# Modulated layer norm, causal attention and a top-4 mixture of experts

A Trainium2 kernel in raw Bass, and a series of changes to it. Each change is traced through the code, then its result is given.

The kernel runs its phases over 2048 tokens one after another: modulation with projection, attention, routing, experts and a weighted combine. The first phase walks four chunks of 512 tokens; `tensor` transposes and projects, `scalar` modulates and adds biases, `gpsimd` and `vector` take part in the rotary embedding, and `sync` moves data. Attention takes 16 heads as eight pairs held alternately in two stacks, each with its own `q_st` and `k_st`; while one pair is scored, the maxima of the next pair are computed as `ITEMS` woven into the same `timeline`. Each engine runs its own program, and counting semaphores such as `s_pj`, `s_s`, `s_red` and `s_mod` order every exchange of a buffer between them.

## The inputs

The reference program's inputs, by name, type and shape:

~~~text
L0_attn_x: float32 [1, 2048, 512]
L0_attn_Wqkv_w: float32 [1536, 512]
L0_attn_Wqkv_b: float32 [1536]
L0_ffn_gate_w: float32 [32, 512]
L0_ffn_Wg: float32 [32, 512, 192]
L0_ffn_Wu: float32 [32, 512, 192]
L0_ffn_Wd: float32 [32, 192, 512]
L0_ffn_cWg: float32 [16, 512, 128]
L0_ffn_cWu: float32 [16, 512, 128]
L0_ffn_cWd: float32 [16, 128, 512]
L0_c: float32 [1, 512]
L0_wmod: float32 [512, 3072]
~~~

## The kernel

This version passes the check below. Parts that the changes do not touch are left out, as marked.

~~~python
from contextlib import ExitStack
import numpy as np
import concourse.bass as bass
from concourse import mybir
F32 = mybir.dt.float32
F32R = mybir.dt.float32r
F16 = mybir.dt.float16
I32 = mybir.dt.int32
U32 = mybir.dt.uint32
ALU = mybir.AluOpType
ACT = mybir.ActivationFunctionType
AX = mybir.AxisListType
P = 128
T, D = 2048, 512
H, DH = 16, 32
KT = D // P
TT = T // P
CH = 512
NCH = T // CH
EPS = 1e-5
GROUPS_1, GROUPS_2 = (0, 1, 2), (3, 4, 5)
SWAP = [(i + DH // 2) % DH for i in range(DH)]
# ... lines 23 to 32 left out
def mod_row(nc, out, wmod, silu_cb):
    for k in range(KT):
        last = nc.tensor.matmul(out[:, :], silu_cb[:, k], wmod[:, k], start=(k == 0), stop=(k == KT - 1))
    return last
def gate_floor(nc, dve, out, gate, scratch, step, before):
    n = [before]
    def link(ins):
        n[0] += 1
        ins.then_inc(step, 1)
        dve.wait_ge(step, n[0])
    link(nc.vector.tensor_scalar(scratch[:, 0], gate, -1.0, 0.25, ALU.mult, ALU.max))
    link(nc.vector.tensor_scalar(scratch[:, 1], gate, 0.25, None, ALU.max))
    link(nc.vector.tensor_tensor(scratch[:, 1], scratch[:, 1], scratch[:, 0], ALU.max))
    link(nc.vector.tensor_scalar(scratch[:, 0], gate, 0.0, 2.0, ALU.is_ge, ALU.mult))
    link(nc.vector.tensor_scalar(scratch[:, 0], scratch[:, 0], -1.0, None, ALU.add))
    link(nc.vector.tensor_tensor(out, scratch[:, 0], scratch[:, 1], ALU.mult))
def modulation_and_projection(nc, d, keep):
    with ExitStack() as ctx:
        sb = lambda name, shape, dt=F32: ctx.enter_context(nc.sbuf_tensor(name, shape, dt))
        sem = lambda name: ctx.enter_context(nc.semaphore(name))
        pb = lambda name: ctx.enter_context(nc.psum_tensor(name, [P, CH], F32))
# ... lines 54 to 108 left out
        JOBS = 8
# ... lines 110 to 140 left out
        def _(pool):
            nc.gpsimd.memset(ident[:, :], 0.0).then_inc(s_const, 1)
            pool.wait_ge(s_const, 1)
            nc.gpsimd.affine_select(out=ident[:, :], in_=ident[:, :], compare_op=ALU.not_equal, fill=1.0,
                                    base=0, pattern=[[-1, P]], channel_multiplier=1).then_inc(s_const, 1)
            nc.gpsimd.memset(v_all[:, :, :, DH:DH + 1], 1.0).then_inc(s_const, 1)
            nc.gpsimd.memset(eps_col[:, :], EPS).then_inc(s_const, 1)
            pool.wait_ge(s_silu, 1)
            nc.gpsimd.tensor_copy(silu_cb[:, :, :], silu_c[:, :].unsqueeze(2).to_broadcast([P, KT, P])).then_inc(s_sb, 1)
            pool.wait_ge(s_tab, 16 * 8)
            with pool.Fori(0, NCH) as c:
                for j in range(JOBS):
                    wait_apart(pool, s_bi, c * JOBS + j + 1, s_tab)
                    if j >= 2:
                        pool.wait_ge(s_rot, c * JOBS + j - 1)
                    nc.gpsimd.tensor_tensor(by_cos[:, j % 2], biased[:, j % 2], cos_t[:, bass.ds(c * CH, CH)],
                                            ALU.mult).then_inc(s_cos, 1)
                pool.wait_ge(s_rot, c * JOBS + JOBS)
        @block.scalar
        def _(act):
# ... lines 161 to 163 left out
            def modulate(c, b):
                act.wait_ge(s_mv, c + 1)
                nc.scalar.activation(std[:, :], meanvar[:, :, 1], ACT.Sqrt, bias=eps_col[:, :]).then_inc(s_std, 1)
                for k in range(KT):
# ... lines 168 to 170 left out
                    nc.scalar.activation(h_t[:, b, k], tp[k % 2][:, :], ACT.Identity, bias=mod_col[:, 0, k:k + 1],
                                         scale=mod_col[:, 1, k:k + 1]).then_inc(s_ht, 1)
            def chunk(c, b, last):
                for j in range(JOBS):
                    act.wait_ge(s_pj, c * 12 + j + 1)
                    if j >= 2:
                        act.wait_ge(s_cos, c * JOBS + j - 1)
                        act.wait_ge(s_sw, c * JOBS + j - 1)
                    nc.scalar.activation(biased[:, j % 2], pj[j % 4][:, :], ACT.Identity,
                                         bias=b_qk[:, j:j + 1]).then_inc(s_bi, 1)
                    act.wait_ge(s_rot, c * JOBS + j + 1)
                    if j >= 2:
                        act.wait_ge(s_store[j % 2], (c * (JOBS // 2) + j // 2) * 32)
                    nc.scalar.activation(part_hi[:, j % 2], rotated[:, j % 2], ACT.Copy).then_inc(s_hi, 1)
                if not last:
                    modulate(c + 1, 1 - b)
                for p in range(2):
                    act.wait_ge(s_store[p], (c + 1) * (JOBS * 16))
# ... lines 189 to 195 left out
        def _(dve):
            def ln(c, first):
                if not first:
                    dve.wait_ge(s_x, (NCH - 1) * 16)
                for t in range(4):
                    nc.vector.bn_stats(stats[:, t], x_all[:, bass.ds(c * 4 + t, 1)].rearrange("p o n -> p (o n)")).then_inc(s_st, 1)
                wait_apart(dve, s_st, c * 4 + 4, s_x0)
                for t in range(4):
# ... lines 204 to 212 left out
            def mod_part(i):
                dve.wait_ge(s_mod, i + 1)
                nc.vector.tensor_scalar(mod_col[:, i], pm[i][:, 0:KT], float(i), None,
                                        ALU.add).then_inc(s_modc, 1)
            def chunk(c, last):
                for j in range(JOBS):
                    n = c * JOBS + j
# ... lines 220 to 240 left out
                for t in range(4):
                    dve.wait_ge(s_pj, c * 12 + JOBS + t + 1)
                    nc.vector.tensor_tensor(v_all[:, bass.ds(c * 4 + t, 1), :, 0:DH].rearrange("p o h w -> p (o h) w"),
                                            pj[t % 4][:, :].rearrange("p (h w) -> p h w", w=DH),
                                            b_v[:, :].rearrange("p (h w) -> p h w", w=DH), ALU.add).then_inc(s_v, 1)
            dve.wait_ge(s_x0, 16)
            ln(0, True)
            mod_part(0)
            mod_part(1)
            dve.wait_ge(s_tab, 16 * 8)
            with dve.Fori(0, NCH // 2 - 1) as pair:
                chunk(pair * 2, False)
                chunk(pair * 2 + 1, False)
            chunk(NCH - 2, False)
            chunk(NCH - 1, True)
            dve.wait_ge(s_mod, 3)
            gate_floor(nc, dve, gate_row[:, 0], pm[0][:, :], floor_t, s_flo, 0)
        @block.tensor
        def _(pe):
            def transposes(c):
                pe.wait_ge(s_xn, c * 4 + 4)
                for k in range(KT):
                    if k >= 2:
                        pe.wait_ge(s_ht, c * KT + k - 1)
                    for t in range(4):
                        last = nc.tensor.transpose(tp[k % 2][:, t * P:(t + 1) * P], x_n[:, t, k * P:(k + 1) * P],
                                                   ident[:, :])
                    last.then_inc(s_tp, 1)
            def chunk(c, b, first, last):
                for j in range(JOBS + 4):
                    if j % 4 == 0:
# ... lines 272 to 291 left out
            for g in GROUPS_1[:2]:
                pe.wait_ge(s_wmod[g], 16)
                mod_columns(nc, pm[g], wmod[:, g], silu_c).then_inc(s_mod, 1)
            transposes(0)
            chunk(0, 0, True, False)
            with pe.Fori(0, NCH // 2 - 1) as pair:
                chunk(pair * 2 + 1, 1, False, False)
                chunk(pair * 2 + 2, 0, False, False)
            chunk(NCH - 1, 1, False, True)
            pe.wait_ge(s_sb, 1)
            pe.wait_ge(s_wmod[2], 16)
            mod_row(nc, pm[0], wmod[:, 2], silu_cb).then_inc(s_mod, 1)
PAIRS = H // 2
BLK = 2 * NCH
QK_ROWS = 3 * DH
MASK = -56576.0
def block_pairs():
    return [(h, c, kt) for h in range(2) for c in range(NCH) for kt in range(0, 4 * c + 4, 2)]
def first_query(c, kt):
    return 0 if c == 0 and kt == 1 else max(0, (kt - 4 * c) * P)
def pv_until(k):
# ... lines 313 to 315 left out
SLOTS = block_pairs()
UNITS = max_units()
LAST_OF_CHUNK = [n for n, (i, c, _) in enumerate(UNITS) if i % 4 == 3 and c == i // 4]
N_S = len(SLOTS)
N_BLK = 2 * N_S
KEEP_P = 8
PV_LAG = 2
FOLD_LAG = 4
UNIT_FROM, UNIT_TO = 3, N_S - 3
def max_items():
    out = []
    for n in range(len(UNITS)):
        out.append(("unit", n))
        out += [("rows", cq) for cq, last in enumerate(LAST_OF_CHUNK) if n == last + 3]
    return out + [("rows", NCH - 1)]
ITEMS = max_items()
N_I = len(ITEMS)
ROWS_ITEM = [ITEMS.index(("rows", cq)) for cq in range(NCH)]
# ... lines 334 to 340 left out
def attention(nc, d, keep):
    with ExitStack() as ctx:
        sb = lambda name, shape, dt=F32: ctx.enter_context(nc.sbuf_tensor(name, shape, dt))
        sem = lambda name: ctx.enter_context(nc.semaphore(name))
        pb = lambda name, shape: ctx.enter_context(nc.psum_tensor(name, shape, F32))
# ... lines 346 to 365 left out
        s_bank = pb("s_bank", [P, 2, CH])
        m_bank = pb("m_bank", [P, 2, 2, CH])
        o_bank = pb("o_bank", [P, 2, CH])
        s_cst = sem("constants_set2")
        s_zero = sem("o_bank_zeroed")
        s_lead = [[sem(f"stack{b}{h}_leading_loaded") for h in range(2)] for b in range(2)]
        s_ld = [[sem(f"stack{b}{h}_loaded") for h in range(2)] for b in range(2)]
        s_vh = sem("v_head_copied")
        s_max = sem("max_scores_done")
        s_red = sem("max_reduced")
        s_mq = sem("max_of_chunk_done")
        s_nh = sem("neg_hi_done")
        s_nc = sem("neg_cols_done")
# ... lines 379 to 392 left out
        s_flo = sem("gate_floor2")
        block = ctx.enter_context(nc.Block())
        MASKED = [n for n, (h, c, kt) in enumerate(SLOTS) if kt >= 4 * c]
        @block.sync
        def _(sp):
            parts = d["qk_parts"]
            def load(pair, b, h, leading=(True, False)):
                order = [(0, 0), (0, 1), (1, 0)] if h == 0 else [(0, 1), (0, 0), (1, 0)]
                src = bass.ds((pair * 2 + h) * DH, DH)
                for lead in leading:
                    for r, (qp, kp) in enumerate(order):
                        if ((qp, kp) == (0, 0)) == lead:
                            done = (s_lead if lead else s_ld)[b][h]
                            rows = slice(r * DH, (r + 1) * DH)
                            sp.dma_start(q_st[b][h][rows, :].bitcast(F32), parts[qp, 0, src, :]).then_inc(done, 16)
                            sp.dma_start(k_st[b][h][rows, :].bitcast(F32), parts[kp, 1, src, :]).then_inc(done, 16)
            def place_max(pair, b, cq):
                sp.wait_ge(s_red, pair * N_I + ROWS_ITEM[cq] + 1)
                for h in range(2):
                    for part in range(2):
                        r = h * 8 + part * 4
                        sp.dma_start(q_st[b][h][QK_ROWS + part:QK_ROWS + part + 1, cq * CH:(cq + 1) * CH].bitcast(F32),
                                     neg_rows[r:r + 4, cq % 2, :].bitcast(F32)).then_inc(s_mrow[cq], 16)
            def step(it, s, more):
                st = 2 * it + s
                place_max(st + 1, 1 - s, 0)
                place_max(st + 1, 1 - s, 1)
                if more:
                    sp.wait_ge(s_s, st * N_BLK + N_BLK // 2)
                    load(st + 2, s, 0)
                place_max(st + 1, 1 - s, 2)
                place_max(st + 1, 1 - s, 3)
                if more:
                    sp.wait_ge(s_s, st * N_BLK + N_BLK)
                    load(st + 2, s, 1)
            for leading in ((True,), (False,)):
                for h in range(2):
                    load(0, 0, h, leading)
            for h in range(2):
                load(1, 1, h)
            for i, g in enumerate(GROUPS_2):
                sp.dma_start(wmod[:, i], d["wmod"].rearrange("(k p) (g n) -> g p k n", p=P, n=D)[g]).then_inc(s_wmod, 16)
            for cq in range(NCH):
                place_max(0, 0, cq)
            with sp.Fori(0, PAIRS // 2 - 1) as it:
                for s in range(2):
                    step(it, s, True)
            step(PAIRS // 2 - 1, 0, False)
            for c in range(NCH):
                sp.wait_ge(s_mrow[c], PAIRS * 64)
        @block.gpsimd
        def _(pool):
            def copy_v(head, h):
                nc.gpsimd.tensor_copy(v_h[h][:, :, :], v_all[:, :, bass.ds(head, 1), :].rearrange("p t o w -> p t (o w)")
                                      ).then_inc(s_vh, 1)
            nc.gpsimd.memset(ident16[:, :], 0.0).then_inc(s_cst, 1)
            nc.gpsimd.memset(mask16[:, :], 0.0).then_inc(s_cst, 1)
            nc.gpsimd.memset(fold[:, :], 0.0).then_inc(s_cst, 1)
            pool.wait_ge(s_cst, 3)
            nc.gpsimd.affine_select(out=ident16[:, :], in_=ident16[:, :], compare_op=ALU.not_equal, fill=1.0,
                                    base=0, pattern=[[-1, P]], channel_multiplier=1).then_inc(s_cst, 1)
            nc.gpsimd.affine_select(out=mask16[:, :], in_=mask16[:, :], compare_op=ALU.is_ge, fill=MASK,
                                    base=0, pattern=[[-1, P]], channel_multiplier=1).then_inc(s_cst, 1)
            nc.gpsimd.affine_select(out=fold[:, :], in_=fold[:, :], compare_op=ALU.not_equal, fill=1.0,
                                    base=0, pattern=[[-1, DH + 1]], channel_multiplier=1).then_inc(s_cst, 1)
            pool.wait_ge(s_cst, 6)
            nc.gpsimd.affine_select(out=fold[:, :], in_=fold[:, :], compare_op=ALU.not_equal, fill=1.0,
                                    base=-P // 2, pattern=[[-1, DH + 1]], channel_multiplier=1).then_inc(s_cst, 1)
            pool.wait_ge(s_cst, 7)
            for h in range(2):
                copy_v(h, h)
            def step(st, first, last):
                for n in MASKED:
                    h, c, kt = SLOTS[n]
                    for j in range(2):
                        blk = 2 * n + j
                        wait_apart(pool, s_exp, st * N_BLK + blk + 1, s_cst)
                        q0 = first_query(c, kt + j)
                        w = (kt + j - 4 * c) * P + P - q0
                        tile = probs[:, blk % KEEP_P, q0:q0 + w]
                        nc.gpsimd.affine_select(out=tile, in_=tile, compare_op=ALU.is_ge, fill=0.0,
                                                base=P - w, pattern=[[1, w]], channel_multiplier=-1).then_inc(s_mask, 1)
                    if c == 0 and kt == 2:
                        if h == 0 and not first:
                            wait_apart(pool, s_pv, st * N_BLK, s_cst)
                            copy_v(2 * st + 1, 1)
                        if h == 1 and not last:
                            wait_apart(pool, s_pv, st * N_BLK + N_BLK // 2, s_cst)
                            copy_v(2 * st + 2, 0)
            step(0, True, False)
            with pool.Fori(0, PAIRS // 2 - 1) as it:
                for s in range(2):
                    step(2 * it + 1 + s, False, False)
            step(PAIRS - 1, False, True)
        @block.scalar
        def _(act):
            def copy_o(st, k, first):
                act.wait_ge(s_pv, st * N_BLK + pv_until(k))
                if not (first and k < 2):
                    act.wait_ge(s_comb, 8 * st + k - 1)
                nc.scalar.activation(o_t[:, k % 2], o_bank[:, k % 2], ACT.Copy).then_inc(s_oe, 1)
            def step(st, first, last):
                for n in range(N_S):
                    h, c, kt = SLOTS[n]
                    for j in range(2):
                        blk = 2 * n + j
                        act.wait_ge(s_s, st * N_BLK + blk + 1)
                        if not (first and blk < KEEP_P):
                            act.wait_ge(s_pv, st * N_BLK + blk - KEEP_P + 1)
                        q0 = first_query(c, kt + j)
                        nc.scalar.activation(probs[:, blk % KEEP_P, q0:], s_bank[:, blk % 2, q0:], ACT.Exp,
                                             scale=DH ** -0.5).then_inc(s_exp, 1)
                    if n >= PV_LAG and ended_chunk(n - PV_LAG) is not None:
                        copy_o(st, ended_chunk(n - PV_LAG), first)
                    if n == PV_LAG - 1 and not first:
                        copy_o(st - 1, 2 * NCH - 1, False)
                if last:
                    copy_o(st, 2 * NCH - 1, first)
            act.wait_ge(s_zero, 1)
            step(0, True, False)
            with act.Fori(0, PAIRS // 2 - 1) as it:
                for s in range(2):
                    step(2 * it + 1 + s, False, False)
            step(PAIRS - 1, False, True)
        @block.vector
        def _(dve):
            def reduce_unit(pair, y, u):
                i, c, w = UNITS[u]
                dve.wait_ge(s_max, pair * N_I + y + 1)
                nc.vector.tensor_reduce(max_part[:, :, i, c], m_bank[:, y % 2, :, 0:w], AX.X, ALU.max).then_inc(s_red, 1)
            def max_of_chunk(pair, cq):
                m = pair * NCH + cq
                dve.wait_ge(s_red, pair * N_I + ITEMS.index(("unit", LAST_OF_CHUNK[cq])) + 1)
                nc.vector.tensor_reduce(max_q[:, :, :], max_part[:, :, 4 * cq:4 * cq + 4, 0:cq + 1], AX.X,
                                        ALU.max).then_inc(s_mq, 1)
                dve.wait_ge(s_mq, m + 1)
                nc.vector.tensor_scalar(neg_hi[:, :, :], max_q[:, :, :], -1.0, None, ALU.mult).then_inc(s_nh, 1)
                dve.wait_ge(s_nh, m + 1)
                nc.vector.tensor_copy(neg_cols[:, :, 0], neg_hi[:, :, :]).then_inc(s_nc, 1)
                nc.vector.scalar_tensor_tensor(neg_cols[:, :, 1], max_q[:, :, :], -1.0, neg_hi[:, :, :], ALU.mult,
                                               ALU.subtract).then_inc(s_nc, 1)
            def copy_rows(pair, y, cq, first):
                dve.wait_ge(s_max, pair * N_I + y + 1)
                if cq >= 2:
                    dve.wait_ge(s_mrow[cq - 2], (pair + 1) * 64)
# ... lines 538 to 540 left out
            def item(pair, y, first):
                what, arg = ITEMS[y]
                if what == "rows":
                    copy_rows(pair, y, arg, first)
                else:
                    reduce_unit(pair, y, arg)
                    if arg in LAST_OF_CHUNK:
                        max_of_chunk(pair, LAST_OF_CHUNK.index(arg))
            def normalize(st, k, head):
                h, c = divmod(k, 4)
                dve.wait_ge(s_comb, 8 * st + k + 1)
                o = o_bank[:, k % 2, 0:4 * (DH + 1)].rearrange("p (i w) -> p i w", i=4)
                nc.vector.reciprocal(rden[:, :], o[:, :, DH]).then_inc(s_rd, 1)
                dve.wait_ge(s_rd, 8 * st + k + 1)
                nc.vector.tensor_tensor(out_h[:, :, :], o[:, :, 0:DH], rden[:, :].unsqueeze(2).to_broadcast([P, 4, DH]),
# ... lines 556 to 559 left out
                                        ALU.mult).then_inc(s_og, 1)
                dve.wait_ge(s_og, 8 * st + k + 1)
                nc.vector.tensor_tensor(x_all[:, 4 * c:4 * c + 4, cols], x_all[:, 4 * c:4 * c + 4, cols], out_h[:, :, :],
                                        ALU.add).then_inc(s_x2, 1)
                dve.wait_ge(s_x2, 8 * st + k + 1)
            nc.vector.memset(o_bank[:, :, :], 0.0).then_inc(s_zero, 1)
            for b in range(2):
                for h in range(2):
                    nc.vector.memset(k_st[b][h][QK_ROWS:QK_ROWS + 2, :].bitcast(F32), 1.0).then_inc(s_zero, 1)
            for y in range(N_I):
                item(0, y, True)
            for i in range(2):
                dve.wait_ge(s_mod, i + 1)
                nc.vector.tensor_scalar(mod_col[:, 2 + i], s_bank[:, i, 0:KT], float(i), None, ALU.add).then_inc(s_modc, 1)
            dve.wait_ge(s_mod, 3)
            gate_floor(nc, dve, gate_row[:, 1], o_bank[:, 1], floor_t, s_flo, 0)
            def step(st, first, last):
                for what, arg in timeline(first, last):
                    if what == "item":
                        item(st + 1, arg, False)
                    elif what == "fold":
                        normalize(st, arg, 2 * st + arg // NCH)
                    elif what == "fold before":
                        normalize(st - 1, arg, 2 * st - 2 + arg // NCH)
# ... lines 584 to 589 left out
        def _(pe):
# ... lines 591 to 603 left out
            def item(pair, b, y, first):
                if not (first and y < 2):
                    pe.wait_ge(s_red, pair * N_I + y - 1)
                what, arg = ITEMS[y]
                if what == "unit":
                    unit(pair, b, y, arg)
                else:
                    pe.wait_ge(s_nc, 2 * (pair * NCH + arg) + 2)
                    nc.tensor.transpose(m_bank[0:16, y % 2, 0, 0:P], neg_cols[:, :, :, :].rearrange("p h s i -> p (h s i)"),
                                        ident[:, :]).then_inc(s_max, 1)
            def scores(st, s, n, first):
                h, c, kt = SLOTS[n]
                for j in range(2):
# ... lines 617 to 620 left out
                    nc.tensor.matmul(s_bank[:, blk % 2, q0:], k_st[s][h][:, (kt + j) * P:(kt + j + 1) * P],
                                     q_st[s][h][:, c * CH + q0:(c + 1) * CH], start=True, stop=True).then_inc(s_s, 1)
            def pv(st, n, first):
                h, c, kt = SLOTS[n]
# ... lines 625 to 642 left out
            def fold_o(st, k):
                pe.wait_ge(s_oe, 8 * st + k + 1)
                for i in range(4):
                    last = nc.tensor.matmul(o_bank[:, k % 2, i * (DH + 1):(i + 1) * (DH + 1)], o_t[:, k % 2, i * P:(i + 1) * P],
                                            fold[:, :], start=True, stop=True)
                last.then_inc(s_comb, 1)
            pe.wait_ge(s_cst, 7)
            pe.wait_ge(s_zero, 5)
            for h in range(2):
                pe.wait_ge(s_lead[0][h], 32)
            late = [(i, m) for i in range(2) for m in range(KT)]
            for y in range(N_I):
                if y == N_I - 1:
                    mod_row(nc, o_bank[:, 1], wmod[:, 2], silu_cb).then_inc(s_mod, 1)
                item(0, 0, y, True)
                if y >= N_I // 2 and y % 2 == 0 and late:
                    i, m = late.pop(0)
                    pe.wait_ge(s_wmod, 48)
                    last = mod_columns(nc, s_bank[:, i], wmod[:, i], silu_c, [m])
                    if m == KT - 1:
                        last.then_inc(s_mod, 1)
            pe.wait_ge(s_modc, 2)
            def step(st, s, first, last, loaded, loaded_next):
                for what, arg in timeline(first, last):
                    if what == "scores":
                        h, c, kt = SLOTS[arg]
                        if h == 0 and kt == 0:
                            pe.wait_ge(s_mrow[c], (st + 1) * 64)
                        if c == 0 and kt == 0:
                            pe.wait_ge(s_ld[s][h], loaded * 64)
                        scores(st, s, arg, first)
                    elif what == "pv":
                        pv(st, arg, first)
                    elif what == "pv before":
                        pv(st - 1, arg, False)
                    elif what == "item":
                        if arg == 0:
                            for h in range(2):
                                pe.wait_ge(s_lead[1 - s][h], loaded_next * 32)
                        item(st + 1, 1 - s, arg, False)
                    elif what == "fold":
                        fold_o(st, arg)
                    elif what == "fold before":
                        fold_o(st - 1, arg)
            step(0, 0, True, False, 1, 1)
            with pe.Fori(0, PAIRS // 2 - 1) as it:
                step(2 * it + 1, 1, False, False, it + 1, it + 2)
                step(2 * it + 2, 0, False, False, it + 2, it + 2)
            step(PAIRS - 1, 1, False, True, PAIRS // 2, None)
def timeline(first, last):
    out = []
    for n in range(N_S + FOLD_LAG if last else N_S):
        if n < N_S:
            out.append(("scores", n))
        if not last:
            out += [("item", y) for y in items_of(n)]
        if n < FOLD_LAG:
            k = ended_chunk(n - FOLD_LAG)
            if not first and k is not None:
                out.append(("fold before", k))
        elif ended_chunk(n - FOLD_LAG) is not None:
            out.append(("fold", ended_chunk(n - FOLD_LAG)))
        if n < PV_LAG:
            if not first:
                out.append(("pv before", N_S + n - PV_LAG))
        elif n - PV_LAG < N_S:
            out.append(("pv", n - PV_LAG))
    return out
E_N, TOP = 32, 4
SLOT_TILE = 320
SUBS = [(0, P), (P, P), (2 * P, SLOT_TILE - 2 * P)]
REGION = -(-T // SLOT_TILE) * SLOT_TILE
N_MORE = REGION // SLOT_TILE - 1
CHUNKS = E_N // 2
ALL_SLOTS = E_N * REGION
PAIRS_MAX = CHUNKS + T * TOP // SLOT_TILE
LISTED = CHUNKS + E_N
ROWS = T * TOP
I_BIG, I_SMALL = 192, 128
I_REST = I_BIG - P
GU_COLS = 2 * I_BIG
SATURATED = 16.6355
def weight_buffers(nc, ctx):
    sb = lambda name, shape: ctx.enter_context(nc.sbuf_tensor(name, shape, F32))
    sem = lambda name: ctx.enter_context(nc.semaphore(name))
# ... lines 728 to 736 left out
def load_expert(eng, d, keep, e, b):
    eng.dma_start(keep["w_gu"][b][:, :, :], d["w_gu"][bass.ds(e, 1)].rearrange("o (k p) n -> p (o k) n", p=P)
                  ).then_inc(keep["w_gu_loaded"][b], 16)
    w_d, loaded = keep["w_d"][b], keep["w_d_loaded"][b]
    eng.dma_start(w_d[:, 0, :], d["w_d"][bass.ds(e, 1), 0:P].rearrange("o p n -> p (o n)")).then_inc(loaded, 16)
    for rows in (slice(0, I_REST), slice(I_REST, 2 * I_REST)):
        eng.dma_start(w_d[rows, 1, :], d["w_d"][bass.ds(e, 1), P:I_BIG].rearrange("o p n -> p (o n)")).then_inc(loaded, 16)
def load_chunk(eng, d, keep, c):
    eng.dma_start(keep["c_gu"][:, :, :], d["w_gu_s"][bass.ds(c, 1)].rearrange("o (k p) n -> p (o k) n", p=P)
# ... lines 746 to 748 left out
def route(nc, d, keep):
    with ExitStack() as ctx:
        sb = lambda name, shape, dt=F32: ctx.enter_context(nc.sbuf_tensor(name, shape, dt))
        sem = lambda name: ctx.enter_context(nc.semaphore(name))
        pb = lambda name, shape: ctx.enter_context(nc.psum_tensor(name, shape, F32))
# ... lines 754 to 831 left out
        def _(sp):
            sp.dma_start(gate_w[:, :, :], d["gate_t"].rearrange("(k p) e -> p k e", p=P)).then_inc(s_gw, 16)
            for b in range(2):
                load_expert(sp, d, keep, b, b)
                if b == 0:
                    load_chunk(sp, d, keep, 0)
            sp.wait_ge(s_cst, 5)
            n = P * 5
            full = ALL_SLOTS // n
# ... lines 841 to 857 left out
        @block.gpsimd
        def _(pool):
            nc.gpsimd.iota(blank[:, :], [[0, 5], [1, P]], base=ROWS, channel_multiplier=0).then_inc(s_cst, 1)
            nc.gpsimd.memset(zero_rows[:, :], 0.0).then_inc(s_cst, 1)
            nc.gpsimd.memset(ones_h[:, :], 1.0).then_inc(s_cst, 1)
            nc.gpsimd.memset(eps_col[:, :], EPS).then_inc(s_cst, 1)
            nc.gpsimd.memset(ones_f[:, :], 1.0).then_inc(s_cst, 1)
            pool.wait_ge(s_cst, 5)
            nc.gpsimd.affine_select(out=before[:, :], in_=ones_h[:, :], compare_op=ALU.is_gt, fill=0.0,
                                    base=0, pattern=[[1, P]], channel_multiplier=-1).then_inc(s_cst2, 1)
            nc.gpsimd.iota(expert_no[:, :], [[1, E_N]], base=0, channel_multiplier=0,
                           allow_small_or_imprecise_dtypes=True).then_inc(s_cst2, 1)
            nc.gpsimd.iota(region_of[:, :], [[REGION, E_N]], base=0, channel_multiplier=0,
                           allow_small_or_imprecise_dtypes=True).then_inc(s_cst2, 1)
            nc.gpsimd.iota(row_no[:, :, :], [[1, TOP], [TOP * P, TT]], base=0, channel_multiplier=TOP).then_inc(s_cst2, 1)
            nc.gpsimd.iota(start_v[:, :, :], [[SLOT_TILE, N_MORE], [2 * REGION, CHUNKS]], base=SLOT_TILE,
                           channel_multiplier=0, allow_small_or_imprecise_dtypes=True).then_inc(s_cst2, 1)
            nc.gpsimd.iota(number_1[:, :], [[0, 1]], base=1, channel_multiplier=1,
                           allow_small_or_imprecise_dtypes=True).then_inc(s_cst2, 1)
            nc.gpsimd.iota(first_i[:, 0:1], [[0, 1]], base=0, channel_multiplier=1).then_inc(s_cst2, 1)
            nc.gpsimd.iota(first_i[:, 1:2], [[0, 1]], base=0, channel_multiplier=2 * REGION).then_inc(s_cst2, 1)
            pool.wait_ge(s_blank, 16)
            for c in range(NCH):
                b = c % 2
                pool.wait_ge(s_slot, c + 1)
                for t in range(4):
                    for k in range(TOP):
                        nc.gpsimd.indirect_dma_start(
                            out=d["slots"], out_offset=bass.IndirectOffsetOnAxis(ap=slot_i[:, c, k, t:t + 1], axis=0),
                            in_=row_no[:, k, 4 * c + t:4 * c + t + 1], in_offset=None).then_inc(s_scat, 16)
            pool.wait_ge(s_scat, 16 * TOP * TT)
        @block.scalar
        def _(act):
            def modulate(c, b):
                act.wait_ge(s_mv, c + 1)
                nc.scalar.activation(std[:, :], meanvar[:, :, 1], ACT.Sqrt, bias=eps_col[:, :]).then_inc(s_std, 1)
                for k in range(KT):
                    act.wait_ge(s_tp, c * KT + k + 1)
                    nc.scalar.activation(h_t[:, b, k], tp[k % 2][:, :], ACT.Identity, bias=mod_col[:, 2, k:k + 1],
                                         scale=mod_col[:, 3, k:k + 1]).then_inc(s_ht, 1)
            act.wait_ge(s_cst, 5)
            modulate(0, 0)
            for c in range(NCH):
                if c + 1 < NCH:
                    modulate(c + 1, (c + 1) % 2)
                act.wait_ge(s_d, c * 2 + 1)
                nc.scalar.activation(top_exp[:, :, :], top_logit[:, :, :], ACT.Exp).then_inc(s_e, 1)
        @block.vector
        def _(dve):
# ... lines 907 to 922 left out
            def choose(c, b):
                steps = [0]
                def link(ins, wait=True):
                    steps[0] += 1
                    ins.then_inc(chain, 1)
                    if wait:
                        dve.wait_ge(chain, c * LINKS + steps[0])
                spread_k = lambda ap: ap.unsqueeze(1).to_broadcast([P, TOP, 4, E_N])
                dve.wait_ge(s_lg, c + 1)
                if c == 0:
                    dve.wait_ge(s_cst2, 8)
                link(nc.vector.tensor_copy(logits[:, :, :], lg[b][:, :, :]), False)
                link(nc.vector.tensor_scalar(capped[:, :, :], lg[b][:, :, :], SATURATED, None, ALU.min))
                for t in range(4):
                    link(nc.vector.max(top_v[:, t], capped[:, t]), t == 3)
                for t in range(4):
                    link(nc.vector.max_index(top_i[:, t], top_v[:, t], capped[:, t]), t == 3)
# ... lines 940 to 967 left out
                                             top_rec[:, :].unsqueeze(1).to_broadcast([P, TOP, 4]), ALU.mult))
                assert steps[0] == LINKS
            LINKS = 22
            with nc.allow_low_precision("a count of zero"):
                nc.vector.memset(count_h[:, :], 0.0).then_inc(s_zc, 1)
            dve.wait_ge(s_zc, 1)
            normalize(0, 0)
            for c in range(NCH):
                if c + 1 < NCH:
                    if c >= 1:
                        dve.wait_ge(s_xns[(c + 1) % 2], 16 * ((c + 1) // 2))
                    normalize(c + 1, (c + 1) % 2)
                choose(c, c % 2)
# ... lines 981 to 1002 left out
        @block.tensor
        def _(pe):
            pe.wait_ge(s_gw, 16)
            pe.wait_ge(s_cst2, 8)
            def route_logits(c, b):
                pe.wait_ge(s_xn, c * 4 + 4)
                for k in range(KT):
                    if k >= 2:
                        pe.wait_ge(s_ht, c * KT + k - 1)
                    for t in range(4):
                        last = nc.tensor.transpose(tp[k % 2][:, t * P:(t + 1) * P], x_n[:, b, t, k * P:(k + 1) * P],
                                                   ident[:, :])
                    last.then_inc(s_tp, 1)
                pe.wait_ge(s_ht, (c + 1) * KT)
                for t in range(4):
                    for k in range(KT):
                        last = nc.tensor.matmul(lg[b][:, t], h_t[:, b, k, t * P:(t + 1) * P], gate_w[:, k],
                                                start=(k == 0), stop=(k == KT - 1))
                last.then_inc(s_lg, 1)
            route_logits(0, 0)
            for c in range(NCH):
# ... lines 1024 to 1031 left out
                nc.tensor.matmul(pos[:, b], ones_h[:, :], count_h[:, :].unsqueeze(1).to_broadcast([P, 4, E_N]),
                                 start=False, stop=True).then_inc(s_pos, 1)
                if c + 1 < NCH:
                    route_logits(c + 1, 1 - b)
            pe.wait_ge(s_d, 2 * NCH)
            nc.tensor.matmul(tot, ones_h[:, :], count_h[:, :], start=True, stop=True).then_inc(s_tot, 1)
SMALL_SCALE = 0.05
JOBS_GU = [("big", 0, P), ("big", P, P), ("big", 2 * P, P), ("small", 0, P), ("small", P, P)]
def experts(nc, d, keep):
    with ExitStack() as ctx:
        sb = lambda name, shape, dt=F32: ctx.enter_context(nc.sbuf_tensor(name, shape, dt))
        sem = lambda name: ctx.enter_context(nc.semaphore(name))
        pb = lambda name, shape: ctx.enter_context(nc.psum_tensor(name, shape, F32))
# ... lines 1045 to 1087 left out
        def _(sp):
            def entry(it, what, top):
                return sp.value_load(tile_list[0:1, bass.ds(it * 2 + what, 1)], min_val=0, max_val=top)
            def pair_of(it):
                return (entry(it, 0, CHUNKS - 1), entry(it, 1, (E_N - 2) * REGION + REGION - SLOT_TILE))
            def load_rows(pair, b, to, loaded):
                start = pair[1]
                s = start + b * REGION
                n = SLOT_TILE // P
                sp.dma_start(to[b][:, 0:n], d["slots"][bass.ds(s, n * P), :].rearrange("(p j) o -> p (j o)", p=P)
                             ).then_inc(loaded[b], 16)
                sp.dma_start(to[b][0:SLOT_TILE - n * P, n:n + 1], d["slots"][bass.ds(s + n * P, SLOT_TILE - n * P), :]
                             ).then_inc(loaded[b], 16)
            n = bound(sp)
            pair = pair_of(0)
# ... lines 1103 to 1132 left out
        def _(pool):
            def gather(g, b):
                wait_apart(pool, s_tok, g + 1, one)
                for j, (s0, n) in enumerate(SUBS):
                    nc.gpsimd.indirect_dma_start(
                        out=x_g[b][0:n, j, :], out_offset=None, in_=d["x_norm"],
                        in_offset=bass.IndirectOffsetOnAxis(ap=toks_i[b][0:n, j:j + 1], axis=0)).then_inc(s_xg[b], 16)
            pool.sem_inc(one, 1)
            n = bound(pool)
            gather(0, 0)
            with pool.Fori(0, n) as it:
                for b in range(2):
                    g = it * 2 + b
                    gather(g + 1, 1 - b)
                    for j, (s0, m) in enumerate(SUBS):
                        wait_apart(pool, s_yc, g * 3 + j + 1, one)
                        nc.gpsimd.indirect_dma_start(
                            out=d["y_rows"], out_offset=bass.IndirectOffsetOnAxis(ap=rows_i[b][0:m, j:j + 1], axis=0),
                            in_=y_sb[b][0:m, j, :], in_offset=None).then_inc(s_ys[b], 16)
# ... lines 1152 to 1275 left out
        def _(pe):
# ... lines 1277 to 1286 left out
            THREE = ((0, 0), (0, 1), (1, 0))
# ... lines 1288 to 1327 left out
def combine(nc, d, keep):
    with ExitStack() as ctx:
        sb = lambda name, shape, dt=F32: ctx.enter_context(nc.sbuf_tensor(name, shape, dt))
        sem = lambda name: ctx.enter_context(nc.semaphore(name))
        x_all, gate_row, weights = (keep[n] for n in ("x_all", "gate_row", "weights"))
        BUFS = 4
# ... lines 1334 to 1345 left out
        def _(sp):
            for t in range(TT):
                if t >= BUFS:
                    sp.wait_ge(s_acc, 3 * (t - BUFS) + 3)
                sp.dma_start(y_in[t % BUFS][:, :, :], y_view[t]).then_inc(s_in[t % BUFS], 16)
        @block.scalar
        def _(act):
            for t in range(TT):
                act.wait_ge(s_in[t % BUFS], 16 * (t // BUFS) + 16)
                if t >= 2:
                    act.wait_ge(s_gate, t - 1)
                nc.scalar.activation(acc[t % 2][:, :], y_in[t % BUFS][:, 0, :], ACT.Copy,
                                     scale=weights[:, 0, t:t + 1]).then_inc(s_w0, 1)
                if t:
                    act.wait_ge(s_res, t)
                    act.dma_start(d["out"][(t - 1) * P:t * P, :], res[(t - 1) % 2][:, :]).then_inc(s_out[(t - 1) % 2], 16)
            act.wait_ge(s_res, TT)
            act.dma_start(d["out"][(TT - 1) * P:TT * P, :], res[(TT - 1) % 2][:, :]).then_inc(s_out[(TT - 1) % 2], 16)
            for b in range(2):
                act.wait_ge(s_out[b], 16 * TT // 2)
        @block.vector
        def _(dve):
            def finish(t):
                dve.wait_ge(s_gate, t + 1)
                if t >= 2:
                    dve.wait_ge(s_out[t % 2], 16 * (t // 2))
                nc.vector.tensor_tensor(res[t % 2][:, :], acc[t % 2][:, :], x_all[:, t], ALU.add).then_inc(s_res, 1)
            for t in range(TT):
                dve.wait_ge(s_w0, t + 1)
                dve.wait_ge(s_in[t % BUFS], 16 * (t // BUFS) + 16)
                for k in range(1, TOP):
                    if k > 1:
                        dve.wait_ge(s_acc, 3 * t + k - 1)
                    nc.vector.scalar_tensor_tensor(acc[t % 2][:, :], y_in[t % BUFS][:, k], weights[:, k, t:t + 1],
                                                   acc[t % 2][:, :], ALU.mult, ALU.add).then_inc(s_acc, 1)
                if t:
                    finish(t - 1)
            finish(TT - 1)
        @block.gpsimd
        def _(pool):
            for t in range(TT):
                pool.wait_ge(s_acc, 3 * t + 3)
                nc.gpsimd.tensor_tensor(acc[t % 2][:, :], acc[t % 2][:, :], gate_row[:, 1], ALU.mult).then_inc(s_gate, 1)
def adaln_moe_kernel(nc, d):
    scratch = lambda name, shape, dt=F32: nc.dram_tensor(name, shape, dt, kind="Internal").ap()
# ... lines 1391 to 1396 left out
    with ExitStack() as ctx:
        sb = lambda name, shape, dt=F32: ctx.enter_context(nc.sbuf_tensor(name, shape, dt))
# ... lines 1399 to 1409 left out
        with ExitStack() as early:
            v_all = early.enter_context(nc.sbuf_tensor("v_all", [P, TT, H, DH + 1], F32))
# ... lines 1412 to 1423 left out
def kernel(**inputs):
# ... lines 1425 to 1447 left out
    d = {n: nc.dram_tensor(f"in_{n}", v.shape, mybir.dt.from_np(v.dtype), kind="ExternalInput").ap() for n, v in arrays.items()}
    d["out"] = nc.dram_tensor("out", (T, D), F32, kind="ExternalOutput").ap()
# ... lines 1450 to 1453 left out
~~~

## The check

Each version is built for the chip and then run in the instruction-level simulator with its race detector on. The run must end, and the outputs must be finite and agree with the reference within bounds. A version can fail by a data race (a PSUM bank conflict among them), a semaphore race, a deadlock, NaN or inf, wrong values, a read of memory that it has not written, or a refusal by the build. The simulator fills memory that was never written with NaN and refuses most reads of bytes that still belong to an earlier tile.

## Change 1, to the kernel above

This one passes the check and is taken as given; some later changes start from it.

~~~diff
--- before.py
+++ after.py
@@ -321,7 +321,7 @@
 KEEP_P = 8
 PV_LAG = 2
 FOLD_LAG = 4
-UNIT_FROM, UNIT_TO = 3, N_S - 3
+UNIT_FROM, UNIT_TO = 5, N_S - 3
 def max_items():
     out = []
     for n in range(len(UNITS)):
@@ -1006,6 +1006,8 @@
             pe.wait_ge(s_cst2, 8)
             def route_logits(c, b):
                 pe.wait_ge(s_xn, c * 4 + 4)
+                if c == 0:
+                    pe.wait_ge(s_cst2, 8)
                 for k in range(KT):
                     if k >= 2:
                         pe.wait_ge(s_ht, c * KT + k - 1)
~~~

## Change 2, on top of change 1

~~~diff
--- before.py
+++ after.py
@@ -252,9 +252,9 @@
                 chunk(pair * 2, False)
                 chunk(pair * 2 + 1, False)
             chunk(NCH - 2, False)
-            chunk(NCH - 1, True)
             dve.wait_ge(s_mod, 3)
             gate_floor(nc, dve, gate_row[:, 0], pm[0][:, :], floor_t, s_flo, 0)
+            chunk(NCH - 1, True)
         @block.tensor
         def _(pe):
             def transposes(c):
@@ -297,10 +297,10 @@
             with pe.Fori(0, NCH // 2 - 1) as pair:
                 chunk(pair * 2 + 1, 1, False, False)
                 chunk(pair * 2 + 2, 0, False, False)
-            chunk(NCH - 1, 1, False, True)
             pe.wait_ge(s_sb, 1)
             pe.wait_ge(s_wmod[2], 16)
             mod_row(nc, pm[0], wmod[:, 2], silu_cb).then_inc(s_mod, 1)
+            chunk(NCH - 1, 1, False, True)
 PAIRS = H // 2
 BLK = 2 * NCH
 QK_ROWS = 3 * DH
@@ -369,6 +369,7 @@
         s_cst = sem("constants_set2")
         s_zero = sem("o_bank_zeroed")
         s_lead = [[sem(f"stack{b}{h}_leading_loaded") for h in range(2)] for b in range(2)]
+        s_ones = sem("ones_of_k_set")
         s_ld = [[sem(f"stack{b}{h}_loaded") for h in range(2)] for b in range(2)]
         s_vh = sem("v_head_copied")
         s_max = sem("max_scores_done")
@@ -459,6 +460,10 @@
             nc.gpsimd.affine_select(out=fold[:, :], in_=fold[:, :], compare_op=ALU.not_equal, fill=1.0,
                                     base=-P // 2, pattern=[[-1, DH + 1]], channel_multiplier=1).then_inc(s_cst, 1)
             pool.wait_ge(s_cst, 7)
+            for b in range(2):
+                for h in range(2):
+                    nc.gpsimd.memset(k_st[b][h][QK_ROWS:QK_ROWS + 2, :].bitcast(F32), 1.0).then_inc(s_ones, 1)
+            pool.wait_ge(s_ones, 4)
             for h in range(2):
                 copy_v(h, h)
             def step(st, first, last):
@@ -647,12 +652,12 @@
                                             fold[:, :], start=True, stop=True)
                 last.then_inc(s_comb, 1)
             pe.wait_ge(s_cst, 7)
-            pe.wait_ge(s_zero, 5)
             for h in range(2):
                 pe.wait_ge(s_lead[0][h], 32)
             late = [(i, m) for i in range(2) for m in range(KT)]
             for y in range(N_I):
                 if y == N_I - 1:
+                    pe.wait_ge(s_zero, 1)
                     mod_row(nc, o_bank[:, 1], wmod[:, 2], silu_cb).then_inc(s_mod, 1)
                 item(0, 0, y, True)
                 if y >= N_I // 2 and y % 2 == 0 and late:
@@ -662,6 +667,7 @@
                     if m == KT - 1:
                         last.then_inc(s_mod, 1)
             pe.wait_ge(s_modc, 2)
+            pe.wait_ge(s_ones, 4)
             def step(st, s, first, last, loaded, loaded_next):
                 for what, arg in timeline(first, last):
                     if what == "scores":
@@ -1006,8 +1012,6 @@
             pe.wait_ge(s_cst2, 8)
             def route_logits(c, b):
                 pe.wait_ge(s_xn, c * 4 + 4)
-                if c == 0:
-                    pe.wait_ge(s_cst2, 8)
                 for k in range(KT):
                     if k >= 2:
                         pe.wait_ge(s_ht, c * KT + k - 1)
~~~

The change moves `mod_row` and `gate_floor` before the last `chunk`, adds `gpsimd` memsets of the `k_st` ones rows counted by `s_ones`, and alters the waits of `pe`. Two things are to be checked: whether all writes to those `k_st` rows are ordered among themselves and before `scores`, and whether `mod_row` writes `pm[0]` only after `mod_part` has read it.

`gpsimd` now runs four memsets of `k_st[b][h][QK_ROWS:QK_ROWS + 2, :]` after `pool.wait_ge(s_cst, 7)`, and all seven increments of `s_cst` are its own. The diff leaves in place the `vector` loop that sets the same rows to 1.0 with `.then_inc(s_zero, 1)`, right after the memset of `o_bank`. Rows 96 and 97 of each `k_st` buffer therefore have two writers. In this phase `gpsimd` waits, up to these memsets, on nothing that `vector` raises, and `vector` does not wait on `s_ones`. The architecture page of the Trainium skill states that engines synchronize only through semaphores, so the two writes of `k_st[0][0]` are unordered: a write-write race. Both store 1.0, so a chip would hold the right value in either order; only the detector's rule is broken.

`scores` itself is behind both writers, through `s_ones` at 4 and through `s_red`, whose reductions follow the `vector` memsets. The second place holds too: `transposes(0)` waits for `s_ht` at 1, raised by an activation that consumes `mod_col`, which `mod_part` filled from `pm[0]`. The race at `k_st` remains.

Verdict: it fails with a data race.

Result: the version failed with a data race.

~~~text
RaceCondition: Single-core race (core 0)
WRITE(k_st00) without proper synchronization with prior op WRITE(k_st00) which is DVE instruction #206, but this WRITE is only synchronized with DVE instructions through #204.
Prior Instruction I-4026 : DVE Memset out=[dt.float32@k_st00_set+196608:[[2048, 2], [1, 2048]]] mode=Const constant=1065353216  update:S[o_bank_zeroed]++1
Current Instruction I-1849 :  PL Memset wait:S[constants_set2]>=7 out=[dt.float32@k_st00_set+196608:[[2048, 2], [1, 2048]]] mode=Const constant=1065353216  update:S[ones_of_k_set]++1
~~~

## Change 3, to the kernel above

~~~diff
--- before.py
+++ after.py
@@ -929,8 +929,6 @@
                         dve.wait_ge(chain, c * LINKS + steps[0])
                 spread_k = lambda ap: ap.unsqueeze(1).to_broadcast([P, TOP, 4, E_N])
                 dve.wait_ge(s_lg, c + 1)
-                if c == 0:
-                    dve.wait_ge(s_cst2, 8)
                 link(nc.vector.tensor_copy(logits[:, :, :], lg[b][:, :, :]), False)
                 link(nc.vector.tensor_scalar(capped[:, :, :], lg[b][:, :, :], SATURATED, None, ALU.min))
                 for t in range(4):
@@ -971,6 +969,8 @@
             with nc.allow_low_precision("a count of zero"):
                 nc.vector.memset(count_h[:, :], 0.0).then_inc(s_zc, 1)
             dve.wait_ge(s_zc, 1)
+            dve.wait_ge(s_gw, 16)
+            dve.wait_ge(s_cst2, 8)
             normalize(0, 0)
             for c in range(NCH):
                 if c + 1 < NCH:
~~~

The change moves the vector engine's wait for `s_cst2` from the first `choose` to before `normalize(0, 0)`, and adds a wait for `s_gw` there. Two things are to be checked: whether `s_gw` and `s_cst2` reach 16 and 8 without any work that the vector engine does after these waits, and whether every constant read in `choose` is still complete before its first use.

`s_gw` is raised by the DMA into `gate_w`, the first statement of `sp`, with no wait ahead of it. The eight increments of `s_cst2` all belong to `gpsimd`: the `affine_select` into `before`, one `iota` each into `expert_no`, `region_of`, `row_no`, `start_v` and `number_1`, and two into `first_i`. Ahead of them stand five instructions counted by `s_cst` and a wait for those five. `pool.wait_ge(s_blank, 16)` and the waits for `s_slot` come only after the eighth. Nothing on either path needs work that `vector` does after its new waits, so both end.

The moved wait stands before `normalize(0, 0)`, hence before the loop that calls `choose(c, c % 2)`, so every instruction of `choose` still follows it in the program of `vector`. Eight instructions give eight increments, so a count of 8 means that all of them have completed. They are issued only after `s_cst` reached 5, so the earlier constants are complete as well. `act` and `pe` take `s_mv` and `s_xn` later, with unchanged counts.

Verdict: it passes the check.

Result: the version passed the check.

## Change 4, on top of change 1

~~~diff
--- before.py
+++ after.py
@@ -252,9 +252,9 @@
                 chunk(pair * 2, False)
                 chunk(pair * 2 + 1, False)
             chunk(NCH - 2, False)
-            chunk(NCH - 1, True)
             dve.wait_ge(s_mod, 3)
             gate_floor(nc, dve, gate_row[:, 0], pm[0][:, :], floor_t, s_flo, 0)
+            chunk(NCH - 1, True)
         @block.tensor
         def _(pe):
             def transposes(c):
@@ -297,10 +297,10 @@
             with pe.Fori(0, NCH // 2 - 1) as pair:
                 chunk(pair * 2 + 1, 1, False, False)
                 chunk(pair * 2 + 2, 0, False, False)
-            chunk(NCH - 1, 1, False, True)
             pe.wait_ge(s_sb, 1)
             pe.wait_ge(s_wmod[2], 16)
             mod_row(nc, pm[0], wmod[:, 2], silu_cb).then_inc(s_mod, 1)
+            chunk(NCH - 1, 1, False, True)
 PAIRS = H // 2
 BLK = 2 * NCH
 QK_ROWS = 3 * DH
@@ -369,6 +369,7 @@
         s_cst = sem("constants_set2")
         s_zero = sem("o_bank_zeroed")
         s_lead = [[sem(f"stack{b}{h}_leading_loaded") for h in range(2)] for b in range(2)]
+        s_ones = sem("ones_of_k_set")
         s_ld = [[sem(f"stack{b}{h}_loaded") for h in range(2)] for b in range(2)]
         s_vh = sem("v_head_copied")
         s_max = sem("max_scores_done")
@@ -459,6 +460,10 @@
             nc.gpsimd.affine_select(out=fold[:, :], in_=fold[:, :], compare_op=ALU.not_equal, fill=1.0,
                                     base=-P // 2, pattern=[[-1, DH + 1]], channel_multiplier=1).then_inc(s_cst, 1)
             pool.wait_ge(s_cst, 7)
+            for b in range(2):
+                for h in range(2):
+                    nc.gpsimd.memset(k_st[b][h][QK_ROWS:QK_ROWS + 2, :].bitcast(F32), 1.0).then_inc(s_ones, 1)
+            pool.wait_ge(s_ones, 4)
             for h in range(2):
                 copy_v(h, h)
             def step(st, first, last):
@@ -563,9 +568,6 @@
                                         ALU.add).then_inc(s_x2, 1)
                 dve.wait_ge(s_x2, 8 * st + k + 1)
             nc.vector.memset(o_bank[:, :, :], 0.0).then_inc(s_zero, 1)
-            for b in range(2):
-                for h in range(2):
-                    nc.vector.memset(k_st[b][h][QK_ROWS:QK_ROWS + 2, :].bitcast(F32), 1.0).then_inc(s_zero, 1)
             for y in range(N_I):
                 item(0, y, True)
             for i in range(2):
@@ -647,12 +649,12 @@
                                             fold[:, :], start=True, stop=True)
                 last.then_inc(s_comb, 1)
             pe.wait_ge(s_cst, 7)
-            pe.wait_ge(s_zero, 5)
             for h in range(2):
                 pe.wait_ge(s_lead[0][h], 32)
             late = [(i, m) for i in range(2) for m in range(KT)]
             for y in range(N_I):
                 if y == N_I - 1:
+                    pe.wait_ge(s_zero, 1)
                     mod_row(nc, o_bank[:, 1], wmod[:, 2], silu_cb).then_inc(s_mod, 1)
                 item(0, 0, y, True)
                 if y >= N_I // 2 and y % 2 == 0 and late:
@@ -662,6 +664,7 @@
                     if m == KT - 1:
                         last.then_inc(s_mod, 1)
             pe.wait_ge(s_modc, 2)
+            pe.wait_ge(s_ones, 4)
             def step(st, s, first, last, loaded, loaded_next):
                 for what, arg in timeline(first, last):
                     if what == "scores":
@@ -1006,8 +1009,6 @@
             pe.wait_ge(s_cst2, 8)
             def route_logits(c, b):
                 pe.wait_ge(s_xn, c * 4 + 4)
-                if c == 0:
-                    pe.wait_ge(s_cst2, 8)
                 for k in range(KT):
                     if k >= 2:
                         pe.wait_ge(s_ht, c * KT + k - 1)
~~~

The change moves `mod_row` and `gate_floor` before the last `chunk`, and moves the `k_st` ones memsets from `vector` to `gpsimd` under `s_ones`. Two things are to be checked: whether every remaining wait on `s_zero` and `s_ones` is reachable and covers the `o_bank` and `k_st` accesses behind it, and whether `dve` can wait for `s_mod` at 3 before `chunk(NCH - 1, True)` without a cycle.

`vector` now raises `s_zero` once, with the memset of `o_bank`, and both waits ask for 1: `act.wait_ge(s_zero, 1)` ahead of its first step, and `pe.wait_ge(s_zero, 1)` ahead of `mod_row(nc, o_bank[:, 1], wmod[:, 2], silu_cb)`. The ones memsets raise `s_ones` to 4 and need only `s_cst` at 7, which `gpsimd` raises itself. Loads into `k_st` end at row 95, so rows 96 and 97 have one writer. `pe` waits for 4 before any `scores`. The first items run ahead of that wait, but they cannot use rows 96 and 97: `place_max` fills those rows of `q_st` from the maxima that the items produce. `pool.wait_ge(s_ones, 4)` holds `copy_v`, which does not touch `k_st`, until the four memsets are complete. The wait dropped from `route_logits` repeats the `pe.wait_ge(s_cst2, 8)` that `pe` has already passed.

On `pe`, `mod_row` follows chunks 0, 1 and 2, which raise `s_pj` to 36. `vector` reaches `dve.wait_ge(s_mod, 3)` after its own chunks 0 to 2, whose last wait asks for 24 + 8 + 4 = 36. `mod_row` itself waits for a weight load into `wmod[:, 2]`, a slot that neither earlier group uses, and for `s_sb`, which `gpsimd` raises before its chunk loop. Neither needs the last chunk of `vector`, so no circle closes.

Verdict: it passes the check.

Result: the version passed the check.

## Change 5, on top of change 3

~~~diff
--- before.py
+++ after.py
@@ -321,7 +321,7 @@
 KEEP_P = 8
 PV_LAG = 2
 FOLD_LAG = 4
-UNIT_FROM, UNIT_TO = 3, N_S - 3
+UNIT_FROM, UNIT_TO = 5, N_S - 3
 def max_items():
     out = []
     for n in range(len(UNITS)):
@@ -396,16 +396,12 @@
         @block.sync
         def _(sp):
             parts = d["qk_parts"]
-            def load(pair, b, h, leading=(True, False)):
+            def load(pair, b, h):
                 order = [(0, 0), (0, 1), (1, 0)] if h == 0 else [(0, 1), (0, 0), (1, 0)]
-                src = bass.ds((pair * 2 + h) * DH, DH)
-                for lead in leading:
-                    for r, (qp, kp) in enumerate(order):
-                        if ((qp, kp) == (0, 0)) == lead:
-                            done = (s_lead if lead else s_ld)[b][h]
-                            rows = slice(r * DH, (r + 1) * DH)
-                            sp.dma_start(q_st[b][h][rows, :].bitcast(F32), parts[qp, 0, src, :]).then_inc(done, 16)
-                            sp.dma_start(k_st[b][h][rows, :].bitcast(F32), parts[kp, 1, src, :]).then_inc(done, 16)
+                for r, (qp, kp) in enumerate(order):
+                    src = bass.ds((pair * 2 + h) * DH, DH)
+                    sp.dma_start(q_st[b][h][r * DH:(r + 1) * DH, :].bitcast(F32), parts[qp, 0, src, :]).then_inc(s_ld[b][h], 16)
+                    sp.dma_start(k_st[b][h][r * DH:(r + 1) * DH, :].bitcast(F32), parts[kp, 1, src, :]).then_inc(s_ld[b][h], 16)
             def place_max(pair, b, cq):
                 sp.wait_ge(s_red, pair * N_I + ROWS_ITEM[cq] + 1)
                 for h in range(2):
@@ -425,11 +421,9 @@
                 if more:
                     sp.wait_ge(s_s, st * N_BLK + N_BLK)
                     load(st + 2, s, 1)
-            for leading in ((True,), (False,)):
+            for b in range(2):
                 for h in range(2):
-                    load(0, 0, h, leading)
-            for h in range(2):
-                load(1, 1, h)
+                    load(b, b, h)
             for i, g in enumerate(GROUPS_2):
                 sp.dma_start(wmod[:, i], d["wmod"].rearrange("(k p) (g n) -> g p k n", p=P, n=D)[g]).then_inc(s_wmod, 16)
             for cq in range(NCH):
@@ -649,11 +643,9 @@
             pe.wait_ge(s_cst, 7)
             pe.wait_ge(s_zero, 5)
             for h in range(2):
-                pe.wait_ge(s_lead[0][h], 32)
+                pe.wait_ge(s_ld[0][h], 96)
             late = [(i, m) for i in range(2) for m in range(KT)]
             for y in range(N_I):
-                if y == N_I - 1:
-                    mod_row(nc, o_bank[:, 1], wmod[:, 2], silu_cb).then_inc(s_mod, 1)
                 item(0, 0, y, True)
                 if y >= N_I // 2 and y % 2 == 0 and late:
                     i, m = late.pop(0)
@@ -661,15 +653,14 @@
                     last = mod_columns(nc, s_bank[:, i], wmod[:, i], silu_c, [m])
                     if m == KT - 1:
                         last.then_inc(s_mod, 1)
+            mod_row(nc, o_bank[:, 1], wmod[:, 2], silu_cb).then_inc(s_mod, 1)
             pe.wait_ge(s_modc, 2)
-            def step(st, s, first, last, loaded, loaded_next):
+            def step(st, s, first, last, loaded):
                 for what, arg in timeline(first, last):
                     if what == "scores":
                         h, c, kt = SLOTS[arg]
                         if h == 0 and kt == 0:
                             pe.wait_ge(s_mrow[c], (st + 1) * 64)
-                        if c == 0 and kt == 0:
-                            pe.wait_ge(s_ld[s][h], loaded * 64)
                         scores(st, s, arg, first)
                     elif what == "pv":
                         pv(st, arg, first)
@@ -678,17 +669,17 @@
                     elif what == "item":
                         if arg == 0:
                             for h in range(2):
-                                pe.wait_ge(s_lead[1 - s][h], loaded_next * 32)
+                                pe.wait_ge(s_ld[1 - s][h], loaded * 96)
                         item(st + 1, 1 - s, arg, False)
                     elif what == "fold":
                         fold_o(st, arg)
                     elif what == "fold before":
                         fold_o(st - 1, arg)
-            step(0, 0, True, False, 1, 1)
+            step(0, 0, True, False, 1)
             with pe.Fori(0, PAIRS // 2 - 1) as it:
-                step(2 * it + 1, 1, False, False, it + 1, it + 2)
-                step(2 * it + 2, 0, False, False, it + 2, it + 2)
-            step(PAIRS - 1, 1, False, True, PAIRS // 2, None)
+                step(2 * it + 1, 1, False, False, it + 2)
+                step(2 * it + 2, 0, False, False, it + 2)
+            step(PAIRS - 1, 1, False, True, None)
 def timeline(first, last):
     out = []
     for n in range(N_S + FOLD_LAG if last else N_S):
@@ -895,7 +886,6 @@
                     act.wait_ge(s_tp, c * KT + k + 1)
                     nc.scalar.activation(h_t[:, b, k], tp[k % 2][:, :], ACT.Identity, bias=mod_col[:, 2, k:k + 1],
                                          scale=mod_col[:, 3, k:k + 1]).then_inc(s_ht, 1)
-            act.wait_ge(s_cst, 5)
             modulate(0, 0)
             for c in range(NCH):
                 if c + 1 < NCH:
~~~

The change merges `s_lead` into `s_ld`, issues `mod_row` after all first items, raises `UNIT_FROM` to 5, and drops the scalar engine's `s_cst` wait in `route`. Two things are to be checked: whether another chain of waits orders the memset of `eps_col` before the `Sqrt` activation, and whether each `s_ld` threshold covers all six loads of the stack that `item` and `scores` read.

The memset of `eps_col` is one of five instructions that raise `s_cst`, and `pool.wait_ge(s_cst, 5)` stands before the eight that raise `s_cst2`. `vector` waits for `s_cst2` at 8 before `normalize(0, 0)`. `modulate(0, 0)` waits for `s_mv` at 1, the statistics from `normalize`, before its `Sqrt` reads `eps_col`. Memset, `s_cst2`, `normalize`, `s_mv` and `Sqrt` form one chain.

`load` issues six DMAs of 16, so each pair adds 96 to `s_ld[b][h]`; even pairs use stack 0 and odd pairs stack 1. `pe` asks 96 of stack 0 at the start and 96 of stack 1 in step 0. Step `2 * it + 1` asks `(it + 2) * 96` of stack 0 for pair `2 * it + 2`, and step `2 * it + 2` the same of stack 1 for pair `2 * it + 3`; each is load number `it + 2` there. `scores` reads a stack one step after that wait. `sp` issues these loads behind waits on `s_red` and `s_s` that the items and scores of the previous step fulfil, so no circle closes. `UNIT_FROM` shifts items in the one `timeline` that `pe` and `dve` both follow. `mod_row` still writes `o_bank[:, 1]` after the waits for `s_zero` at 5 and `s_wmod` at 48, and `dve` waits for `s_mod` at 3 before it reads that bank.

Verdict: it passes the check.

Result: the version passed the check.
